# A change to a kernel

A Trainium2 kernel in Tile. Each change is traced through the code before it is run; then its result is given, and at the end why.

## The kernel

This version passes the check below. Parts that the changes do not touch are left out, as marked.

~~~python
import itertools
from contextlib import ExitStack
import concourse.bass as bass
import concourse.tile as tile
from concourse import mybir
from concourse.bass import ds
from concourse.masks import make_identity
from concourse._compat import with_exitstack
# ... lines 9 to 14 stand in the diff
PSUM = bass.MemoryType.PSUM
DRAM = bass.MemoryType.DRAM
P = 128
J = 17
BIG = 1.0e30
LN_EPS = 1e-5
SB = 4
NC = 4
BINS = P // NC
# ... lines 24 to 63 left out
):
    nc = tc.nc
    N, D = out.shape
    NP = x.shape[0]
    NT = NP // P
    EC = src.shape[1]
    NCH = EC // J
    L, TY, _, _ = Wk.shape
    _, H, RT, HS, _ = Watt.shape
    HP = H // 2
    TG = RT // 16
    TC = TY // NC
    LOW = bins_of_degrees(P * EC / N)
# ... lines 77 to 83 left out
    KO = [sum(GB[:b]) for b in range(NB)]
# ... lines 85 to 88 left out
    PAD = P * EC + P
    STB0 = 4
    NEAR = 64
    assert D == P and H * HS == D and H == 8 and HS == 16 and EC % J == 0 and NP > N and L == 2
    assert max(KB) * H + P <= 512 and max(KB) <= P and min(KB) >= CH and NR >= NP and NB <= P and TY == NC * TC
    WIN = SB * P
    LO, HI = windows_of_types(N, NP - N, TY, WIN)
    WC = max(HI[t] - LO[t] for t in range(TY)) + WIN
# ... lines 97 to 100 left out
    tabs = [dram.tile([NP * RT, 2 * D], F32, name=f"tab{l}") for l in range(L)]
# ... lines 102 to 122 left out
    wkqv = wts.tile([P, 3, TY, D], F32, name="wkqv")
    wq0 = wts.tile([P, TY, D], F32, name="wq0")
    wa = wts.tile([P, TY, D], F32, name="wa")
    bdk = wts.tile([P, RT, 2 * HS], F32, name="bdk")
    bdv = wts.tile([P, RT, 2 * HS], F32, name="bdv")
    prit = wts.tile([P, RT], F32, name="prit")
# ... lines 129 to 135 left out
    def load_edge_weights(l):
        nc.vector.memset(bdk, 0.0)
        nc.vector.memset(bdv, 0.0)
        for h in range(H):
            s = slice(h * HS, (h + 1) * HS)
            c = slice((h % 2) * HS, (h % 2 + 1) * HS)
# ... lines 142 to 144 left out
            (nc.scalar if l else nc.sync).dma_start(prit[s, :],
                                                    pri[l, h:h + 1, :].to_broadcast([HS, RT]))
    def scale_edge_weights():
        first = nc.vector.tensor_scalar(prit, prit, 1.0 / float(HS) ** 0.5, None, op0=ALU.mult)
        nc.vector.tensor_tensor(bdk, bdk, prit.unsqueeze(2).to_broadcast([P, RT, 2 * HS]),
                                op=ALU.mult)
        return first
# ... lines 152 to 192 left out
    on = On()
    def rows(ap, i0, k):
        return ap[i0 * P:(i0 + k) * P, :].rearrange("(i p) d -> p i d", p=P)
    def masked(pool, types, ntb, hT, n):
        for t in types:
            xm = pool.tile([P, SB * P], F32, name="xm", bufs=TC)
            on.vector.scalar_tensor_tensor(xm[:, :n], ntb[:, :n], float(t), hT[:, :n],
                                           op0=ALU.is_equal, op1=ALU.mult)
# ... lines 201 to 206 left out
        some = 2 if len(types) > TC else TC
# ... lines 208 to 221 left out
    def table_block(pool, ps_pool, kT, vT, i, share, bufs, store, w=1):
        for tg in range(TG):
            tt = slice(tg * 16, (tg + 1) * 16)
            st = pool.tile([P, 16, 2 * D], F32, name="st", bufs=bufs)
            for half, (yT, bd) in enumerate(((kT, bdk), (vT, bdv))):
                for hp in range(0, HP, w):
                    pt = ps_pool.tile([P, w, SB * P], F32, name="tb").rearrange(
                        "p b (t c) -> p b t c", t=16)
                    for b in range(w):
                        s = slice((hp + b) * 2 * HS, (hp + b + 1) * 2 * HS)
# ... lines 232 to 234 left out
                    c0 = half * D + hp * 2 * HS
                    to = st[:, :, c0:c0 + w * 2 * HS].rearrange("p t (b c) -> p b t c", b=w)
                    if hp in share:
                        nc.vector.tensor_copy(to, pt)
                    else:
                        stream[nc.scalar] = nc.scalar.copy(to, pt)
                yield
            store(tg, st)
    prep = ctx.enter_context(ExitStack())
    pp = prep.enter_context(tc.tile_pool(name="prep", bufs=1))
    pp2 = prep.enter_context(tc.tile_pool(name="prep2", bufs=2))
    pps = prep.enter_context(tc.tile_pool(name="prep_ps", bufs=1, space=PSUM))
    dsti = pp.tile([P, EC], I32, name="dsti")
    srci = pp.tile([P, EC], I32, name="srci")
    eti = pp.tile([P, EC], I32, name="eti")
    kvi = pp.tile([P, EC], I32, name="kvi")
    nxt = pp.tile([P, 1], I32, name="nxt")
    nti = pp.tile([P, NT], I32, name="nti")
    ntr = pp.tile([NT, P], I32, name="ntr")
    nc.sync.dma_start(ntr, ntype.rearrange("(i p) -> i p", p=P))
    nc.sync.dma_start(dsti, dst[0:P])
    nc.sync.dma_start(nxt, dst[1:P + 1, 0:1])
    nc.sync.dma_start(srci, src)
    nc.sync.dma_start(eti, etype)
# ... lines 259 to 265 left out
    colf = pp.tile([P, P], F32, name="colf")
    rowf = pp.tile([P, 1], F32, name="rowf")
    nc.gpsimd.iota(colf, pattern=[[1, P]], base=0, channel_multiplier=0,
                   allow_small_or_imprecise_dtypes=True)
    nc.gpsimd.iota(rowf, pattern=[[0, 1]], base=0, channel_multiplier=1,
# ... lines 271 to 275 left out
    tp = prep.enter_context(tc.tile_pool(name="tp", bufs=2))
    tnb = prep.enter_context(tc.tile_pool(name="tnb", bufs=7, space=PSUM))
    base_t = pp.tile([P, 2, TY], F32, name="base_t")
    for t in range(TY):
        nc.gpsimd.memset(base_t[:, 0, t:t + 1], float(LO[t]))
        nc.gpsimd.memset(base_t[:, 1, t:t + 1], float(HI[t] - LO[t]))
    caps = pp.tile([P, BINS], F32, name="caps")
    rooms = [P * sum(1 for k in OWN_SLOTS if j == BINS - 1 or k >= LOW + BINS - 1 - j)
             for j in range(BINS)]
# ... lines 285 to 290 stand in the diff
    nc.vector.tensor_copy(ntrf, ntr)
    nt_ps = pps.tile([P, NT], F32, name="ps")
    nc.tensor.transpose(nt_ps, ntrf, ident[:NT, :NT])
    above = pp.tile([P, P], F32, name="above")
    nc.vector.tensor_scalar(above, colf, rowf, None, op0=ALU.is_gt)
    above_b = pp.tile([P, P], BF16, name="above_b")
    nc.vector.tensor_copy(above_b, above)
    upto_b = pp.tile([P, P], BF16, name="upto_b")
# ... lines 299 to 301 left out
    ntf = pp.tile([P, NT], F32, name="ntf")
    nc.vector.tensor_copy(ntf, nt_ps)
    ty1 = tp.tile([P, TY, NT], BF16, name="ty1", tag="st", bufs=STB0)
    nc.vector.tensor_tensor(ty1, ntf.unsqueeze(1).to_broadcast([P, TY, NT]),
                            colf[:, :TY].unsqueeze(2).to_broadcast([P, TY, NT]), op=ALU.is_equal)
    ty1f = ty1.rearrange("p t i -> p (t i)")
    sums_t = tp.tile([P, 4, wide], F32, name="sums_t", tag="st", bufs=STB0)
    cnt_t, run_t, at_t, got_t = (sums_t[:, i] for i in range(4))
    ones = pp.tile([P, P], F32, name="ones")
    nc.vector.memset(ones, 1.0)
    colb = pp.tile([P, P], BF16, name="colb")
    nc.vector.tensor_copy(colb, colf)
    below = pp.tile([P, P], F32, name="below")
    nc.vector.tensor_scalar(below, colf, rowf, None, op0=ALU.is_lt)
    c_pss = [tnb.tile([P, SB * P], F32, name="tb") for _ in range(2)]
    b_pss = [tnb.tile([P, SB * P], F32, name="tb") for _ in range(2)]
    for m, pss in ((ones_b, c_pss), (upto_b, b_pss)):
        for h, ps in enumerate(pss):
# ... lines 320 to 326 stand in the diff
        nc.vector.tensor_tensor(at_t[:, h * half:(h + 1) * half],
                                run_t[:, h * half:(h + 1) * half], b_pss[h][:, :half], op=ALU.add)
    nc.vector.tensor_tensor(got_t, at_t, ty1f, op=ALU.mult)
    place = pp.tile([P, NT], F32, name="place")
    nc.vector.tensor_reduce(place, got_t.rearrange("p (t i) -> p i t", t=TY), axis=AX.X, op=ALU.add)
    placei = pp.tile([P, NT], I32, name="placei")
    nc.vector.tensor_copy(placei, place)
# ... lines 334 to 360 stand in the diff
    nc.vector.scalar_tensor_tensor(inv, inv2[:, 0], float(P), inv2[:, 1], op0=ALU.mult, op1=ALU.add)
    def spans(t):
        end = min(-(-(HI[t] + WIN) // P), NT)
        return LO[t] // P, end, (LO[t + 1] if t + 1 < TY else NT * P) // P
    XB = max(spans(t)[1] - (spans(t - 1)[1] if t else spans(t)[0]) for t in range(TY))
    fetched = []
    def fetch(t):
        old = spans(t - 1)[1] if t else spans(t)[0]
        n = spans(t)[1] - old
        xg = tp.tile([P, XB, D], F32, name="xg", bufs=2) if n else None
        for i in range(n):
            nc.gpsimd.indirect_dma_start(
                out=xg[:, i, :], out_offset=None, in_=x,
                in_offset=bass.IndirectOffsetOnAxis(ap=inv[:, old + i:old + i + 1], axis=0))
        fetched.append(xg)
    fetch(0)
    falls = pp.tile([P, EC], F32, name="falls", tag="lo")
    nc.vector.tensor_tensor(falls[:, :EC - 1], dsti[:, :EC - 1], dsti[:, 1:], op=ALU.is_gt)
    nc.vector.tensor_tensor(falls[:, EC - 1:], dsti[:, EC - 1:], nxt, op=ALU.is_gt)
    nfalls = pp.tile([P, 2], F32, name="nfalls")
    nc.vector.tensor_reduce(nfalls[:, 0:1], falls, axis=AX.X, op=ALU.add)
    lowest = pp.tile([P, 1], F32, name="lowest")
    nc.vector.tensor_copy(lowest, dsti[:, 0:1])
    nc.vector.tensor_scalar(nfalls[:, 1:2], dsti[:, EC - 1:], lowest, None, op0=ALU.subtract)
    nc.vector.tensor_scalar(nfalls[:, 1:2], nfalls[:, 1:2], float(NEAR), None, op0=ALU.is_ge)
    nc.vector.tensor_tensor(nfalls[:, 0:1], nfalls[:, 0:1], nfalls[:, 1:2], op=ALU.max)
    nf_ps = pps.tile([P, 1], F32, name="ps")
    nc.tensor.matmul(nf_ps, ones, nfalls[:, 0:1], start=True, stop=True)
# ... lines 389 to 425 stand in the diff
        nc.sync.dma_start(sk, skip[l:l + 1, :].to_broadcast([P, TY]))
# ... lines 427 to 432 stand in the diff
        tot = pp.tile([P, NT], F32, name="tot")
        yield
        nc.vector.tensor_copy(tot, tot_ps)
        pre_ps = pps.tile([P, NT], F32, name="ps")
        nc.tensor.matmul(pre_ps, above, deg, start=True, stop=True)
        ptr = pp.tile([P, NT], F32, name="ptr")
        yield
        nc.vector.tensor_tensor_scan(ptr, ones[:, :NT], tot, 0.0, op0=ALU.mult, op1=ALU.add)
        nc.vector.tensor_tensor(ptr, ptr, tot, op=ALU.subtract)
# ... lines 442 to 444 left out
    def degrees_any(got):
        loi = pp.tile([P, EC], I32, name="loi", tag="lo")
        hii = pp.tile([P, EC], I32, name="hii", tag="srci")
        lob = pp.tile([P, EC], BF16, name="lob", tag="eti")
        hib = pp.tile([P, EC], BF16, name="hib", tag="onehot")
        nc.vector.tensor_single_scalar(loi, dsti, P - 1, op=ALU.bitwise_and)
        nc.vector.tensor_single_scalar(hii, dsti, 7, op=ALU.arith_shift_right)
# ... lines 452 to 454 left out
        for c in range(NCH):
            cols = slice(c * J, (c + 1) * J)
            ol = tp.tile([P, J, P], BF16, name="ol", tag="st", bufs=STB0)
            oh = tp.tile([P, J, NT], BF16, name="oh", tag="st", bufs=STB0)
            nc.vector.tensor_tensor(ol, lob[:, cols].unsqueeze(2).to_broadcast([P, J, P]),
                                    colb.unsqueeze(1).to_broadcast([P, J, P]), op=ALU.is_equal)
            nc.vector.tensor_tensor(oh, hib[:, cols].unsqueeze(2).to_broadcast([P, J, NT]),
                                    colb[:, :NT].unsqueeze(1).to_broadcast([P, J, NT]),
                                    op=ALU.is_equal)
            for j in range(J):
                nc.tensor.matmul(deg_ps, ol[:, j, :], oh[:, j, :],
                                 start=(c == 0 and j == 0), stop=(c == NCH - 1 and j == J - 1))
# ... lines 467 to 493 stand in the diff
                colf.unsqueeze(1).to_broadcast([P, SB, P]), op=ALU.is_equal)
            oh = pp2.tile([P, SB, NT], BF16, name="oh", tag="rh", bufs=1)
            nc.vector.tensor_tensor(
                oh, at[:, 1, sl].unsqueeze(2).to_broadcast([P, SB, NT]),
                colf[:, :NT].unsqueeze(1).to_broadcast([P, SB, NT]), op=ALU.is_equal)
# ... lines 499 to 505 stand in the diff
            c0, ol, ov = counted.pop(0)
            for c in range(SB):
                for i in range(2):
# ... lines 509 to 526 stand in the diff
        nc.vector.tensor_copy(deg, deg_ps)
        nc.vector.tensor_tensor(deg_far, deg_far, deg, op=ALU.subtract)
        nc.vector.scalar_tensor_tensor(deg, deg_far, far, deg, op0=ALU.mult, op1=ALU.add)
        yield from ordered(got, deg)
    unsorted = nc.values_load(nfi[0:1, 0:1], min_val=0, max_val=P * EC)
    cnt = dram.tile([NP + P, 1], I32, name="cnt")
    order = dram.tile([P * EC, 2], I32, name="order")
    with tc.If(unsorted > 0):
        found = []
        for _ in degrees_any(found):
            pass
        ptr = found[0][1]
# ... lines 539 to 541 left out
        with tc.For_i(0, EC, 1) as j:
            pair = pp.tile([P, 2], I32, name="pair")
            nc.vector.tensor_copy(pair[:, 0:1], dsti[:, ds(j, 1)])
            nc.vector.tensor_copy(pair[:, 1:2], kvi[:, ds(j, 1)])
            df = pp.tile([P, 1], F32, name="df")
            nc.vector.tensor_copy(df, pair[:, 0:1])
            c0 = pp.tile([P, 1], I32, name="c0")
            nc.gpsimd.indirect_dma_start(
                out=c0, out_offset=None, in_=cnt[:],
                in_offset=bass.IndirectOffsetOnAxis(ap=pair[:, 0:1], axis=0))
            dr_ps = pps.tile([P, P], F32, name="ps")
            nc.tensor.transpose(dr_ps, df.to_broadcast([P, P]), ident)
            same = pp.tile([P, P], F32, name="same")
            nc.vector.tensor_scalar(same, dr_ps, df, None, op0=ALU.is_equal)
            prior = pp.tile([P, P], F32, name="prior")
            nc.vector.tensor_tensor(prior, same, below, op=ALU.mult)
            n_same = pp.tile([P, 1], F32, name="n_same")
            nc.vector.tensor_reduce(n_same, same, axis=AX.X, op=ALU.add)
            n_prior = pp.tile([P, 1], F32, name="n_prior")
            nc.vector.tensor_reduce(n_prior, prior, axis=AX.X, op=ALU.add)
            c0f = pp.tile([P, 1], F32, name="c0f")
            nc.vector.tensor_copy(c0f, c0)
# ... lines 564 to 568 left out
            nc.vector.tensor_scalar(last, n_prior, 1.0, n_same, op0=ALU.add, op1=ALU.is_equal)
            spare = pp.tile([P, 1], F32, name="spare")
            nc.vector.tensor_scalar(spare, rowf, float(NP), None, op0=ALU.add)
            nc.vector.tensor_tensor(df, df, spare, op=ALU.subtract)
# ... lines 573 to 575 left out
            nc.gpsimd.indirect_dma_start(
                out=cnt[:], out_offset=bass.IndirectOffsetOnAxis(ap=to[:, 0:1], axis=0),
                in_=c1, in_offset=None)
            nc.gpsimd.indirect_dma_start(
                out=order[:], out_offset=bass.IndirectOffsetOnAxis(ap=pos[:, 0:1], axis=0),
                in_=pair, in_offset=None)
        both = tp.tile([P, EC, 2], I32, name="both", tag="st", bufs=STB0)
        nc.sync.dma_start(both, order.rearrange("(p j) c -> p j c", p=P))
        nc.vector.tensor_copy(dsti, both[:, :, 0])
        nc.vector.tensor_copy(kvi, both[:, :, 1])
    nc.sync.dma_start(kvs[:P * EC, 0].rearrange("(p j) -> p j", p=P), kvi)
    nc.sync.dma_start(kvs[P * EC:, :], zrow)
    for r in range(N * RT, NP * RT, P):
        n = min(P, NP * RT - r)
        nc.sync.dma_start(tabs[1][r:r + n, :], zeros[:n])
    with tc.manual_schedule(engines={mybir.EngineType.Pool, *engines}):
        def rank_order():
            found = []
            yield from degrees(found)
            deg, ptr = found[0]
            real = pp.tile([P, NT], F32, name="real")
            nc.vector.tensor_scalar(real, nodef, float(N), None, op0=ALU.is_lt)
            nc.vector.tensor_tensor(deg, deg, real, op=ALU.mult)
            clsi = pp.tile([P, NT], I32, name="clsi")
            nc.vector.tensor_single_scalar(clsi, nti, TC.bit_length() - 1,
                                           op=ALU.arith_shift_right)
            key = pp.tile([P, NT], F32, name="key")
            nc.vector.tensor_scalar(key, deg, float(LOW), 0.0, op0=ALU.subtract, op1=ALU.max)
            nc.vector.tensor_scalar(key, key, float(BINS - 1), float(BINS - 1),
                                    op0=ALU.min, op1=ALU.subtract)
            nc.vector.scalar_tensor_tensor(key, clsi, float(BINS), key,
                                           op0=ALU.mult, op1=ALU.subtract)
            none = pp.tile([P, NT], F32, name="none")
            nc.vector.tensor_scalar(none, real, -1.0, -float(NR + P), op0=ALU.add, op1=ALU.mult)
            nc.vector.tensor_tensor(key, key, none, op=ALU.add)
            def keys_of(i0, k):
                oc = pp2.tile([P, SB, P], BF16, name="keys", tag="oc")
                nc.vector.tensor_tensor(
                    oc[:, :k], key[:, i0:i0 + k].unsqueeze(2).to_broadcast([P, k, P]),
                    colf.unsqueeze(1).to_broadcast([P, k, P]), op=ALU.is_equal)
# ... lines 616 to 627 left out
            sums = pp.tile([P, 4, P], F32, name="keysums")
            many, upto, placed, limits = (sums[:, i] for i in range(4))
            def classes(of):
                return of.rearrange("p (c j) -> p c j", c=NC)
# ... lines 632 to 637 left out
            nc.vector.tensor_tensor(classes(placed)[:, :, 1:], classes(upto)[:, :, 1:],
                                    classes(upto)[:, :, :BINS - 1], op=ALU.subtract)
            nc.vector.scalar_tensor_tensor(limits, cls, float(CB * P), upto,
# ... lines 641 to 644 left out
            parti = pp2.tile([P, 2, P], I32, name="parti", tag="rl", bufs=1)
            nc.vector.tensor_single_scalar(parti[:, 0], placedi, P - 1, op=ALU.bitwise_and)
            nc.vector.tensor_tensor(parti[:, 1], placedi, parti[:, 0], op=ALU.subtract)
            minus = pp.tile([P, P], BF16, name="minus")
            nc.vector.tensor_scalar(minus, parti[:, 0], is_row[:, 0:1], None, op0=ALU.mult)
            nc.vector.scalar_tensor_tensor(minus, parti[:, 1], is_row[:, 1:2], minus,
# ... lines 651 to 653 left out
            nc.vector.tensor_tensor(past.rearrange("p j c -> p c j"), classes(many),
                                    classes(placed), op=ALU.subtract)
# ... lines 656 to 658 left out
            nc.vector.tensor_scalar(full, upto[:, P - 1:P], float(MB * P), None, op0=ALU.is_gt)
# ... lines 660 to 662 left out
            nc.vector.tensor_tensor(pastf, upto, pastf, op=ALU.subtract)
            shifts = placed
            nc.vector.scalar_tensor_tensor(classes(shifts), past.rearrange("p j c -> p c j"),
                                           float(MIXED0), classes(limits),
                                           op0=ALU.add, op1=ALU.subtract)
# ... lines 668 to 672 left out
            for i0, k in superblocks(NT):
# ... lines 674 to 685 left out
                nc.vector.tensor_reduce(here, oc[:, :k].rearrange("p k c -> p c k"), axis=AX.X,
                                        op=ALU.add)
                was, seen = seen, pp2.tile([P, P], BF16, name="seen")
# ... lines 689 to 692 left out
                for got, what in ((move, shifts), (room, limits)):
                    to = pp2.tile([P, SB, P], F32, name="rl", bufs=1)
                    nc.vector.tensor_tensor(to[:, :k], oc[:, :k],
                                            what.unsqueeze(1).to_broadcast([P, k, P]), op=ALU.mult)
                    nc.vector.tensor_reduce(got[:, i0:i0 + k], to[:, :k], axis=AX.X, op=ALU.add)
                    yield
                to = pp2.tile([P, SB, P], F32, name="rl", bufs=1)
                nc.vector.tensor_tensor(to[:, :k], oc[:, :k], c_ps[:, :k], op=ALU.mult)
                nc.vector.tensor_reduce(rank[:, i0:i0 + k], to[:, :k], axis=AX.X, op=ALU.add)
# ... lines 702 to 705 left out
            nc.vector.tensor_tensor(rank, rank, nodef, op=ALU.subtract)
# ... lines 707 to 711 left out
            nc.vector.tensor_single_scalar(parts[:, 0], ranki, P - 1, op=ALU.bitwise_and)
# ... lines 713 to 717 left out
            for c, what in enumerate((ptr, deg, nti)):
# ... lines 719 to 721 left out
            for i0, k in superblocks(NT):
                sl = slice(i0, i0 + k)
                ol = pp2.tile([P, SB, P], F32, name="rl", bufs=1)
                nc.vector.tensor_tensor(
                    ol[:, :k], partf[:, 0, sl].unsqueeze(2).to_broadcast([P, k, P]),
                    colf.unsqueeze(1).to_broadcast([P, k, P]), op=ALU.is_equal)
                oh = pp2.tile([P, SB, NB], F32, name="rh", bufs=1)
                nc.vector.tensor_tensor(
                    oh[:, :k], partf[:, 1, sl].unsqueeze(2).to_broadcast([P, k, NB]),
                    colf[:, :NB].unsqueeze(1).to_broadcast([P, k, NB]), op=ALU.is_equal)
                ov = pp2.tile([P, SB, 4, NB], F32, name="rv", bufs=1)
                nc.vector.tensor_tensor(
                    ov[:, :k], oh[:, :k].unsqueeze(2).to_broadcast([P, k, 4, NB]),
                    say[:, sl].unsqueeze(3).to_broadcast([P, k, 4, NB]), op=ALU.mult)
# ... lines 736 to 744 left out
            nc.vector.tensor_scalar(nonempty, degr, 0.0, None, op0=ALU.is_gt)
            gap = pp.tile([P, NB], F32, name="gap")
            nc.vector.tensor_scalar(gap, meta[:, 0], 0.0, float(NP + 1),
                                    op0=ALU.is_equal, op1=ALU.mult)
            nc.vector.tensor_tensor(meta[:, 0], meta[:, 0], gap, op=ALU.add)
            nc.vector.tensor_scalar(node, meta[:, 0], -1.0, None, op0=ALU.add)
            for tg in range(TG):
                nc.vector.tensor_scalar(row2[:, tg], meta[:, 0], float(TG), float(tg - TG),
                                        op0=ALU.mult, op1=ALU.add)
            some = pp.tile([P, NB], I32, name="some")
            nc.vector.tensor_scalar(some, meta[:, 0], -1.0, float(NP - 1),
# ... lines 756 to 762 left out
            yield "gathers"
            rest_at = []
            beside = limits_of(meta, full, rest_at)
            stored = []
            for i0, k in superblocks(NB):
                for b in range(i0, i0 + k):
                    nc.gpsimd.indirect_dma_start(
                        out=ell[:, KO[b]:KO[b] + (OWN if b == TOP else KB[b])], out_offset=None,
                        in_=kvs[:],
                        in_offset=bass.IndirectOffsetOnAxis(ap=start[:, b:b + 1], axis=0))
                    nc.vector.tensor_scalar(neg[:, NO[b]:NO[b] + KB[b]], colf[:, :KB[b]],
# ... lines 774 to 782 stand in the diff
                        out=xr[:, i, :], out_offset=None, in_=x,
                        in_offset=bass.IndirectOffsetOnAxis(ap=some[:, i0 + i:i0 + i + 1], axis=0))
                    if i % 2 or i == k - 1:
                        next(beside, None)
                        yield "gathers"
                stored.append((rows(xrd, i0, k), xr[:, :k]))
                if i0 <= TOP < i0 + k:
                    for _ in beside:
                        pass
# ... lines 792 to 798 stand in the diff
            nc.vector.tensor_scalar(past[:, 0:1], degr[:, TOP:TOP + 1], float(OWN), 0.0,
                                    op0=ALU.subtract, op1=ALU.max)
            many = pp.tile([P, 1], I32, name="many_rows")
            nc.vector.tensor_scalar(many, past[:, 0:1], float(REST - 1), None, op0=ALU.add)
            nc.vector.tensor_single_scalar(many, many, REST.bit_length() - 1,
                                           op=ALU.arith_shift_right)
            nc.vector.tensor_copy(past[:, 1:2], many)
            row_ps = pps.tile([P, 2], F32, name="ps")
# ... lines 807 to 809 left out
            ends = pp.tile([P, 2], F32, name="row_ends")
            nc.vector.tensor_copy(ends[:, 0:1], row_ps[:, 0:1])
            nc.vector.tensor_tensor(ends[:, 1:2], ends[:, 0:1], past[:, 1:2], op=ALU.add)
            crowd = pp.tile([P, 1], F32, name="crowd")
            nc.vector.tensor_scalar(crowd, row_ps[:, 1:2], float(P), None, op0=ALU.is_gt)
            nc.vector.tensor_scalar(rows_of, colf, ends[:, 0:1], None, op0=ALU.is_ge)
            nc.vector.scalar_tensor_tensor(rows_of, colf, ends[:, 1:2], rows_of,
                                           op0=ALU.is_lt, op1=ALU.mult)
            say = pp.tile([P, 2], F32, name="say_rows")
            nc.vector.tensor_scalar(say[:, 0:1], ends[:, 0:1], -float(REST), float(OWN),
                                    op0=ALU.mult, op1=ALU.add)
            nc.vector.tensor_tensor(say[:, 0:1], say[:, 0:1], meta[:, 1, TOP:TOP + 1], op=ALU.add)
            nc.vector.tensor_copy(say[:, 1:2], ends[:, 0:1])
# ... lines 823 to 830 left out
            at = pp.tile([P, 1], I32, name="rest_at")
            nc.vector.scalar_tensor_tensor(at, rowf, float(REST), got[:, 0:1],
                                           op0=ALU.mult, op1=ALU.add)
            rest_at.append(at)
            nc.vector.tensor_tensor(got[:, 1:2], rowf, got[:, 1:2], op=ALU.subtract)
            nc.vector.tensor_scalar(nth, colf[:, :RK], got[:, 1:2], None, op0=ALU.is_equal)
            yield
            onehot = pp.tile([P, NB, TY], F32, name="onehot")
            nc.vector.tensor_tensor(onehot, meta[:, 3].unsqueeze(2).to_broadcast([P, NB, TY]),
                                    colf[:, :TY].unsqueeze(1).to_broadcast([P, NB, TY]),
                                    op=ALU.is_equal)
            for l in range(L):
                sk = sks[l]
                oa = pp.tile([P, NB, TY], F32, name="oa", tag="srci")
                nc.vector.tensor_tensor(oa, onehot, sk.unsqueeze(1).to_broadcast([P, NB, TY]),
                                        op=ALU.mult)
                nc.vector.tensor_reduce(alpha[:, l], oa, axis=AX.X, op=ALU.add)
# ... lines 848 to 852 left out
            for b in range(NB):
                nc.vector.memset(room[:, b:b + 1], float(KB[b]))
# ... lines 855 to 857 left out
            nc.vector.tensor_tensor(room, degr, room, op=ALU.is_gt)
            nc.vector.tensor_reduce(two[:, 0:1], room, axis=AX.X, op=ALU.max)
            nc.vector.tensor_tensor(two[:, 0:1], two[:, 0:1], full, op=ALU.max)
            nc.vector.tensor_tensor(two[:, 0:1], two[:, 0:1], crowd, op=ALU.max)
            nc.vector.tensor_reduce(two[:, 1:2], degr, axis=AX.X, op=ALU.max)
# ... lines 863 to 866 left out
            nc.vector.tensor_reduce(most, two_ps, axis=AX.X, op=ALU.max)
# ... lines 868 to 870 left out
            nc.vector.tensor_tensor(over, mt_ps[:, 0:1], odd[0:1, :], op=ALU.max)
# ... lines 872 to 874 left out
        held = {}
        def first0(got):
            n = spans(0)[1]
            assert HI[0] == 0 and HI[1] <= WIN == n * P
            xg = fetched.pop(0)
            hT, kT, vT = (tp.tile([P, w], F32, name=name)
# ... lines 881 to 883 left out
            for i0, k in ((0, 1), (1, n - 1)):
                sl = slice(i0 * P, (i0 + k) * P)
                tr = tnb.tile([P, SB * P], F32, name="tb")
                for i in range(k):
                    nc.tensor.transpose(tr[:, i * P:(i + 1) * P], xg[:, i0 + i, :], ident)
                nc.scalar.copy(hT[:, sl], tr[:, :k * P])
                if i0:
                    yield
                for i, (yT, copy) in enumerate(((kT, nc.scalar.copy), (vT, nc.vector.tensor_copy))):
                    ps = tnb.tile([P, SB * P], F32, name="tb")
                    nc.tensor.matmul(ps[:, :k * P], wkqv[:, i, 0, :], hT[:, sl], start=True, stop=True)
                    put = copy(yT[:, sl], ps[:, :k * P])
# ... lines 896 to 901 stand in the diff
            n = b1 - old
            xg = fetched.pop(0)
            at = nc.values_load(shift_t[0:1, t:t + 1], engines=engines, min_val=0,
                                max_val=HI[t] - LO[t],
                                skip_runtime_bounds_check_because="held between 0 and the most")
            yield
            hT, kT, vT = (tp.tile([P, w], F32, name=name)
                          for name, w in (("hT", WB * P), ("kT", WC), ("vT", WC)))
            if t + 1 < TY and HI[t + 1] - LO[t] > WIN:
                for yT in (kT, vT):
                    nc.gpsimd.memset(yT[:, WIN:HI[t + 1] - LO[t]], 0.0)
            was = spans(t - 1)[0] * P
            for to, of, end in ((hT, held[0], old * P), (kT, held[1], HI[t]),
                                (vT, held[2], HI[t])):
                nc.vector.tensor_copy(to[:, :end - LO[t]], of[:, LO[t] - was:end - was])
            yield
            for i0 in range(0, n, SB):
                k = min(SB, n - i0)
                tr = tnb.tile([P, SB * P], F32, name="tb")
                for i in range(k):
                    nc.tensor.transpose(tr[:, i * P:(i + 1) * P], xg[:, i0 + i, :], ident)
                c0 = (old - b0 + i0) * P
                nc.scalar.copy(hT[:, c0:c0 + k * P], tr[:, :k * P])
                yield
            if b1 == NT and (b1 - b0) * P < HI[t] - LO[t] + WIN:
                nc.vector.memset(hT[:, (b1 - b0) * P:], 0.0)
            for i, yT in enumerate((kT, vT)):
                ps = tnb.tile([P, SB * P], F32, name="tb")
                nc.tensor.matmul(ps, wkqv[:, i, t, :], hT[:, ds(at, WIN)], start=True, stop=True)
                yield
                if i:
                    nc.vector.tensor_copy(yT[:, ds(at, WIN)], ps)
                else:
                    nc.scalar.copy(yT[:, ds(at, WIN)], ps)
# ... lines 936 to 941 left out
        def put0(st, tg, b):
            put = nc.gpsimd.indirect_dma_start(
                out=tabs[0].rearrange("(n t) c -> n (t c)", t=16),
                out_offset=bass.IndirectOffsetOnAxis(ap=rows1[:, tg, b:b + 1], axis=0),
                in_=st.rearrange("p t c -> p (t c)"), in_offset=None,
                bounds_check=NP * TG - 1, oob_is_err=False)
            for other in tables0:
                tc.declare_no_dep(put.ins, other.ins, reason="rows of other nodes")
# ... lines 950 to 954 left out
        for t in range(TY):
            b0, _, b1 = spans(t)
            beside = linears0(got, t + 1) if t + 1 < TY else iter(())
            if not t:
                beside = itertools.chain(first, beside)
            if t + 2 < TY:
                fetch(t + 2)
            for b in range(b0, b1):
                def store(tg, st, b=b):
                    put0(st, tg, b)
                share = (1, 3) if b == 0 or stage in ("gathers", "done") else ()
                for half, _ in enumerate(table_block(tp, tnb, *got[t], b - b0, share, STB0, store)):
# ... lines 967 to 974 left out
    def arm(fast):
# ... lines 976 to 981 left out
        ep = ctx2.enter_context(tc.tile_pool(name="ep", bufs=2))
# ... lines 983 to 988 left out
        if fast:
            mixed = [(NC * CB + i0, k, range(TY)) for i0, k in superblocks(MB)]
# ... lines 991 to 998 left out
        else:
            sbs = [(i0, k, range(TY)) for i0, k in superblocks(NB)]
# ... lines 1001 to 1007 left out
        def old_rows(of, i0, k):
            hr = npl.tile([P, SB, D], F32, name="hr", bufs=3 if fast else 1)
            nc.sync.dma_start(hr[:, :k], rows(of, i0, k))
            return hr
        def q_rows(ps, k, q):
            qT = npl.tile([P, SB * P], F32, name="qT", tag="th")
            on.scalar.copy(qT[:, :k * P], ps[:, :k * P])
# ... lines 1015 to 1017 left out
            on.scalar.copy(q, tq[:, :k * P].rearrange("p (i d) -> p i d", i=k))
# ... lines 1019 to 1028 left out
        def queries1(got, i0, k, types):
            hq = ep.tile([P, SB, 2, D], F32, name="hq", tag="st", bufs=STB)
# ... lines 1031 to 1033 left out
        def edges(l):
# ... lines 1035 to 1040 left out
            def tick(n):
# ... lines 1042 to 1046 left out
                for of in (work, pieces):
                    if of:
                        w = of[0]
                        w[2] += w[1] * n
                        while w[2] >= 1.0:
                            w[2] -= 1.0
                            if next(w[0], of) is of:
                                of.pop(0)
                                break
            def rush(of, gen):
                while any(w[0] is gen for w in of):
                    for _ in of.pop(0)[0]:
                        pass
            def leave():
                for r in results:
                    r[0] -= 1
                if results and results[0][0] <= 0:
                    put_out(*results.pop(0)[1])
            def slots(s):
                return sum(GB[b] for b in range(sbs[s][0], sbs[s][0] + sbs[s][1]))
            def query(s, i):
                if l == 0:
                    return got[s][0][:, i, :], None
                pair = tps.tile([P, 2, SB * P], F32, name="tb")
                nc.scalar.copy(pair[:, 1, :D], got[s][0][:, i, :])
                return pair[:, 1, :D], pair
            def moved(pair, by, what, to):
# ... lines 1074 to 1077 left out
                nc.scalar.copy(to, ps)
            def finished(s, i, chunks, kvt, a, pair, sums, den):
# ... lines 1080 to 1093 left out
                on.vector.tensor_reduce(m, av.rearrange("p k h -> p h k"), axis=AX.X, op=ALU.max)
                yield
                on.vector.tensor_tensor(av, av, m.unsqueeze(1).to_broadcast([P, K, H]),
                                        op=ALU.subtract)
# ... lines 1098 to 1107 left out
                on.vector.tensor_reduce(den[:, i, :], w.rearrange("p k h -> p h k"),
                                        axis=AX.X, op=ALU.add)
# ... lines 1110 to 1127 left out
                if rest is not None:
# ... lines 1129 to 1132 left out
                    on.vector.tensor_reduce(wr, wk.rearrange("p r c -> p c r"), axis=AX.X,
# ... lines 1134 to 1143 left out
                on.vector.tensor_reduce(sums[:, i, :], acc.rearrange("p k c -> p c k"),
                                        axis=AX.X, op=ALU.add)
                if rest is not None:
                    on.vector.tensor_tensor(sums[:, i, :], sums[:, i, :], rest[:, 2, :D],
                                            op=ALU.add)
                if i == k - 1:
                    spread(work, nodes(l, *sbs[s], sums, den, *got[s][1:], lambda gen: table(s, gen)),
# ... lines 1151 to 1168 left out
            for s, (i0, k, types) in enumerate(sbs):
# ... lines 1170 to 1174 left out
                sums = ep.tile([P, SB, D], F32, name="sums")
                den = ep.tile([P, SB, H], F32, name="den")
                for i in range(k):
# ... lines 1178 to 1194 left out
                    for j0, j1 in chunks:
# ... lines 1196 to 1198 left out
                        for j in range(j0, j1):
                            at = KO[b] + j
                            get = nc.gpsimd.indirect_dma_start(
                                out=kv[:, j - j0, :], out_offset=None, in_=tabs[l][:],
                                in_offset=bass.IndirectOffsetOnAxis(ap=ell[:, at:at + 1], axis=0))
                            if at % PAUSES == 0:
                                pause = ep.tile([P, PAUSES, 2, SB * H], BF16, name="pause", bufs=1)
                            for half in range(2):
                                nc.gpsimd.memset(pause[:, at % PAUSES, half], 0.0)
                            if l == 1:
                                for put in puts:
                                    tc.add_manual_dep(
# ... lines 1211 to 1213 left out
                                        reason="rows of the table")
# ... lines 1215 to 1219 left out
                        of = kv[:, 2, :D] if rest else q
                        stream[nc.vector] = nc.vector.tensor_tensor(
                            kk, kk, of.unsqueeze(1).to_broadcast([P, c, D]), op=ALU.mult)
# ... lines 1223 to 1226 left out
                        nc.vector.tensor_reduce(to, kk.rearrange("p k (h d) -> p k h d", h=H),
                                                axis=AX.X, op=ALU.add)
# ... lines 1229 to 1243 left out
                    before = finished(s, i, chunks, kvt, a, pair, sums, den)
# ... lines 1245 to 1247 left out
            while results:
                put_out(*results.pop(0)[1])
            while work or pieces or late:
                if late and not pieces:
                    later()
                for of in (work, pieces, pieces, pieces):
                    if of and next(of[0][0], of) is of:
                        of.pop(0)
            while results:
                put_out(*results.pop(0)[1])
# ... lines 1258 to 1272 left out
        def rstd_of(mv, k):
# ... lines 1274 to 1278 left out
            on.scalar.activation(rs[:, :k], rs[:, :k], AF.Exp, scale=-0.5)
# ... lines 1280 to 1297 left out
        def nodes(l, i0, k, types, sums, den, ntb, hr, table):
# ... lines 1299 to 1301 left out
            hag = yield from normalized(sums, den, i0, k)
# ... lines 1303 to 1309 left out
            on.scalar.activation(th[:, :n], y[:, :n], AF.Tanh, scale=0.5)
            hb = npl.tile([P, SB, D], F32, name="hb")
            for i in range(k):
                on.scalar.activation(hb[:, i, :], hr[:, i, :], AF.Copy,
                                     scale=beta[:, l, i0 + i:i0 + i + 1])
# ... lines 1315 to 1330 left out
            for i in range(k):
                on.vector.scalar_tensor_tensor(hs[:, i, :], hs[:, i, :], mv[:, i, 0:1], gt[:, l],
                                               op0=ALU.subtract, op1=ALU.mult)
# ... lines 1334 to 1342 left out
            if not last:
                if fast and i0 == sbs[0][0]:
                    scale_edge_weights()
                if fast and len(types) > TC:
                    h2 = npl.tile([P, SB * P], F32, name="h2", tag="hb")
                    on.scalar.copy(h2[:, :n], hT[:, :n])
# ... lines 1349 to 1351 left out
                    for js in ((0, 1), (2,)):
                        outs += [nps.tile([P, SB * P], F32, name="nb") for _ in js]
                        for t0 in range(0, TY, 2):
                            xms = list(masked(npl, types[t0:t0 + 2], ntb, h2, n))
                            yield
                            for t, xm in xms:
                                for j in js:
                                    on.tensor.matmul(outs[j][:, :n], wkqv[:, j, t, :], xm[:, :n],
                                                     start=(t == 0), stop=(t == TY - 1))
# ... lines 1361 to 1455 left out
        def edges_any(l):
            with tc.tile_pool(name="sp", bufs=1) as sp:
# ... lines 1458 to 1476 left out
                with tc.For_i(0, rounds, 1):
                    for b in range(NB):
# ... lines 1479 to 1492 left out
                        nc.vector.tensor_reduce(a, kv[:, :D].rearrange("p (h d) -> p h d", h=H),
                                                axis=AX.X, op=ALU.add)
# ... lines 1495 to 1599 left out
~~~

## The check

Each version is built for the chip and then run in the instruction-level simulator with its race detector on. The run must end, and the outputs must be finite and agree with the reference within bounds. A version can fail by a data race, a semaphore race, a deadlock, NaN or inf, wrong values, a read of memory that it has not written, or a refusal by the build. The simulator fills memory that was never written with NaN and refuses most reads of bytes that still belong to an earlier tile. Tile gives a tile its slot at its first write; tiles of one tag take their slots in the order in which the code first writes them, while other ready work may be reordered; a deadlock over slots is found when the kernel is built.

## Change 1, to the kernel above

~~~diff
--- before.py
+++ after.py
@@ -9,6 +9,7 @@
 F32 = mybir.dt.float32
 BF16 = mybir.dt.bfloat16
 I32 = mybir.dt.int32
+U32 = mybir.dt.uint32
 AF = mybir.ActivationFunctionType
 ALU = mybir.AluOpType
 AX = mybir.AxisListType
@@ -285,6 +286,12 @@
     for j in range(BINS):
         if j == 0 or rooms[j] != rooms[j - 1]:
             nc.gpsimd.memset(caps[:, j:], float(rooms[j]))
+    deg_far = pp.tile([P, NT], F32, name="deg_far")
+    nc.gpsimd.memset(deg_far, 0.0)
+    zrow = pp.tile([P, 1], I32, name="zrow")
+    nc.gpsimd.memset(zrow, 0)
+    zeros = pp.tile([P, 2 * D], F32, name="zeros")
+    nc.gpsimd.memset(zeros, 0.0)
     wide = TY * NT
     half = wide // 2
     ntrf = pp.tile([NT, P], F32, name="ntrf")
@@ -320,7 +327,7 @@
             nc.tensor.matmul(ps[:, :half], m, ty1f[:, h * half:(h + 1) * half],
                              start=True, stop=True)
     nc.vector.tensor_copy(cnt_t[:, :half], c_pss[0][:, :half])
-    nc.scalar.copy(cnt_t[:, half:], c_pss[1][:, :half])
+    nc.vector.tensor_copy(cnt_t[:, half:], c_pss[1][:, :half])
     nc.vector.tensor_tensor_scan(run_t, ones[:, 0:1].to_broadcast([P, wide]), cnt_t, 0.0,
                                  op0=ALU.mult, op1=ALU.add)
     for h in range(2):
@@ -334,27 +341,24 @@
     placep = pp.tile([P, 2, NT], I32, name="placep")
     nc.vector.tensor_single_scalar(placep[:, 1], placei, 7, op=ALU.arith_shift_right)
     nc.vector.tensor_single_scalar(placep[:, 0], placei, P - 1, op=ALU.bitwise_and)
-    placeb = pp.tile([P, 2, NT], BF16, name="placeb")
-    nc.vector.tensor_copy(placeb, placep)
+    placeb = pp.tile([P, NT], BF16, name="placeb")
+    nc.vector.tensor_copy(placeb, placep[:, 1])
+    placef = pp.tile([P, NT], F32, name="placef")
+    nc.vector.tensor_copy(placef, placep[:, 0])
     row1 = tp.tile([P, NT, P], BF16, name="row1", tag="st", bufs=STB0)
-    col1 = tp.tile([P, NT, 3, NT], BF16, name="col1", tag="st", bufs=STB0)
+    col1 = tp.tile([P, NT, 2, NT], BF16, name="col1", tag="st", bufs=STB0)
     inv_ps = pps.tile([P, 2, NT], F32, name="ps")
-    sort_cuts = [slice(0, 17), slice(17, 34), slice(34, NT)]
-    for sl in sort_cuts:
+    for i0 in range(0, NT, 17):
+        sl = slice(i0, min(i0 + 17, NT))
         k = sl.stop - sl.start
-        nc.vector.tensor_tensor(col1[:, sl, 2], placeb[:, 1, sl].unsqueeze(2).to_broadcast([P, k, NT]),
+        nc.vector.tensor_tensor(col1[:, sl, 1], placeb[:, sl].unsqueeze(2).to_broadcast([P, k, NT]),
                                 colb[:, :NT].unsqueeze(1).to_broadcast([P, k, NT]), op=ALU.is_equal)
-        nc.gpsimd.tensor_tensor(col1[:, sl, 0], col1[:, sl, 2],
+        nc.vector.tensor_tensor(col1[:, sl, 0], col1[:, sl, 1],
                                 colb[:, sl].unsqueeze(2).to_broadcast([P, k, NT]), op=ALU.mult)
-        nc.scalar.activation(col1[:, sl, 1], col1[:, sl, 2], AF.Copy, scale=rowf)
-    for i0, i1 in ((0, 17), (17, 34), (34, 43), (43, NT)):
-        sl, k = slice(i0, i1), i1 - i0
-        nc.vector.tensor_tensor(
-            row1[:, sl], placeb[:, 0, sl].unsqueeze(2).to_broadcast([P, k, P]),
-            colb.unsqueeze(1).to_broadcast([P, k, P]), op=ALU.is_equal)
-        for i in range(i0, i1):
-            nc.tensor.matmul(inv_ps, row1[:, i], col1[:, i, 0:2], start=(i == 0), stop=(i == NT - 1))
-    nc.vector.scalar_tensor_tensor(kvi, srci, float(RT), eti, op0=ALU.mult, op1=ALU.add)
+        nc.vector.tensor_scalar(col1[:, sl, 1], col1[:, sl, 1], rowf, None, op0=ALU.mult)
+        for i in range(sl.start, sl.stop):
+            nc.vector.tensor_scalar(row1[:, i], colb, placef[:, i:i + 1], None, op0=ALU.is_equal)
+            nc.tensor.matmul(inv_ps, row1[:, i], col1[:, i], start=(i == 0), stop=(i == NT - 1))
     inv2 = pp.tile([P, 2, NT], F32, name="inv2")
     nc.vector.tensor_copy(inv2, inv_ps)
     inv = pp.tile([P, NT], I32, name="inv")
@@ -389,37 +393,17 @@
     rows1 = pp.tile([P, TG, NT], I32, name="rows1")
     for tg in range(TG):
         nc.vector.tensor_scalar(rows1[:, tg], inv, float(TG), float(tg), op0=ALU.mult, op1=ALU.add)
+    nc.vector.scalar_tensor_tensor(kvi, srci, float(RT), eti, op0=ALU.mult, op1=ALU.add)
+    first_t = pp.tile([P, 2, TY], F32, name="first_t")
+    odd_t = pp.tile([P, 2, TY], F32, name="odd_t")
+    runs, cnts = (of.rearrange("p (t i) -> p t i", t=TY) for of in (run_t, cnt_t))
+    nc.vector.tensor_tensor(first_t[:, 0], runs[:, :, 0], cnts[:, :, 0], op=ALU.subtract)
+    nc.vector.tensor_tensor(odd_t[:, 1], runs[:, :, NT - 1], first_t[:, 0], op=ALU.subtract)
+    scale_edge_weights()
     nfi = pp.tile([1, 1], I32, name="nfi")
     nc.vector.tensor_copy(nfi, nf_ps[0:1, :])
     far = pp.tile([P, 1], F32, name="far")
-    nc.vector.tensor_scalar(far, nf_ps, 1.0, None, op0=ALU.min)
-    scale_edge_weights()
-    first_t = pp.tile([P, 2, TY], F32, name="first_t")
-    firsts = [of.rearrange("p (t i) -> p t i", t=TY)[:, :, 0] for of in (run_t, cnt_t)]
-    nc.vector.tensor_tensor(first_t[:, 0], firsts[0], firsts[1], op=ALU.subtract)
-    nc.vector.tensor_tensor(first_t[:, 0], first_t[:, 0], base_t[:, 0], op=ALU.subtract)
-    nc.vector.tensor_scalar(first_t[:, 1], first_t[:, 0], 0.0, None, op0=ALU.max)
-    nc.vector.tensor_tensor(first_t[:, 1], first_t[:, 1], base_t[:, 1], op=ALU.min)
-    shift_t = pp.tile([P, TY], I32, name="shift_t")
-    nc.vector.tensor_copy(shift_t, first_t[:, 1])
-    odd_t = pp.tile([P, 2, TY], F32, name="odd_t")
-    nc.vector.tensor_tensor(odd_t[:, 0], first_t[:, 0], first_t[:, 1], op=ALU.not_equal)
-    nc.vector.tensor_reduce(odd_t[:, 1], cnt_t.rearrange("p (t i) -> p t i", t=TY),
-                            axis=AX.X, op=ALU.add)
-    nc.vector.tensor_scalar(odd_t[:, 1], odd_t[:, 1], float(WIN), None, op0=ALU.is_gt)
-    odd = pp.tile([P, 1], F32, name="odd")
-    nc.vector.tensor_reduce(odd, odd_t.rearrange("p a t -> p (a t)"), axis=AX.X, op=ALU.max)
-    nc.vector.tensor_copy(nti, ntf)
-    is_row = pp.tile([P, 2], F32, name="is_row")
-    for i in range(2):
-        nc.vector.tensor_scalar(is_row[:, i:i + 1], rowf, float(i), -1.0, op0=ALU.is_equal,
-                                op1=ALU.mult)
-    deg_far = pp.tile([P, NT], F32, name="deg_far")
-    nc.vector.memset(deg_far, 0.0)
-    zrow = pp.tile([P, 1], I32, name="zrow")
-    nc.vector.memset(zrow, 0)
-    zeros = pp.tile([P, 2 * D], F32, name="zeros")
-    prepared = nc.vector.memset(zeros, 0.0)
+    prepared = nc.vector.tensor_scalar(far, nf_ps, 1.0, None, op0=ALU.min)
     sks = []
     for l in range(L):
         sk = pp2.tile([P, TY], F32, name="sk")
@@ -427,6 +411,21 @@
         nc.scalar.activation(sk, sk, AF.Sigmoid)
         sks.append(sk)
     prep_order.close()
+    shift_t = pp.tile([P, TY], I32, name="shift_t")
+    odd = pp.tile([P, 1], F32, name="odd")
+    is_row = pp.tile([P, 2], F32, name="is_row")
+    def settled():
+        nc.vector.tensor_tensor(first_t[:, 0], first_t[:, 0], base_t[:, 0], op=ALU.subtract)
+        nc.vector.tensor_scalar(first_t[:, 1], first_t[:, 0], 0.0, None, op0=ALU.max)
+        nc.vector.tensor_tensor(first_t[:, 1], first_t[:, 1], base_t[:, 1], op=ALU.min)
+        nc.vector.tensor_copy(shift_t, first_t[:, 1])
+        nc.vector.tensor_tensor(odd_t[:, 0], first_t[:, 0], first_t[:, 1], op=ALU.not_equal)
+        nc.vector.tensor_scalar(odd_t[:, 1], odd_t[:, 1], float(WIN), None, op0=ALU.is_gt)
+        nc.vector.tensor_reduce(odd, odd_t.rearrange("p a t -> p (a t)"), axis=AX.X, op=ALU.max)
+        nc.vector.tensor_copy(nti, ntf)
+        for i in range(2):
+            nc.vector.tensor_scalar(is_row[:, i:i + 1], rowf, float(i), -1.0, op0=ALU.is_equal,
+                                    op1=ALU.mult)
     def ordered(got, deg):
         tot_ps = pps.tile([P, NT], F32, name="ps")
         nc.tensor.matmul(tot_ps, ones, deg, start=True, stop=True)
@@ -467,27 +466,38 @@
         nc.vector.tensor_copy(deg_far, deg_ps)
         yield from ordered(got, deg_far)
     def degrees(got):
-        rel = pp.tile([P, EC], F32, name="rel", tag="lo")
-        nc.vector.tensor_scalar(rel, dsti, lowest, None, op0=ALU.subtract)
+        rel = pp.tile([P, EC + NEAR], F32, name="rel", tag="lo")
+        nc.vector.tensor_scalar(rel[:, :EC], dsti, lowest, None, op0=ALU.subtract)
+        nc.vector.tensor_scalar(rel[:, EC:], colf[:, :NEAR], -1.0, float(NEAR - 1),
+                                op0=ALU.mult, op1=ALU.add)
         nid = pp.tile([P, NEAR], I32, name="nid")
-        nc.vector.tensor_scalar(nid, colf[:, :NEAR], lowest, None, op0=ALU.add)
+        nc.vector.tensor_scalar(nid, rel[:, EC:], lowest, None, op0=ALU.add)
         parts = pp.tile([P, 2, NEAR], I32, name="nidparts")
         nc.vector.tensor_single_scalar(parts[:, 0], nid, P - 1, op=ALU.bitwise_and)
         nc.vector.tensor_single_scalar(parts[:, 1], nid, 7, op=ALU.arith_shift_right)
-        at = pp.tile([P, 2, NEAR], F32, name="nidat")
+        sums = pp.tile([P, EC], F32, name="sums", tag="eti")
+        near, ends = sums[:, :NEAR], sums[:, NEAR:2 * NEAR + 1]
+        at = sums[:, 3 * NEAR:5 * NEAR].rearrange("p (a c) -> p a c", a=2)
         nc.vector.tensor_copy(at, parts)
         yield
-        near = pp.tile([P, NEAR], F32, name="near")
-        same = pp.tile([P, EC], BF16, name="same_dst", tag="eti")
+        found = pp.tile([P, NEAR], U32, name="found")
+        for c0 in range(0, NEAR, 8):
+            nc.vector.max_index(found[:, c0:c0 + 8], rel[:, EC + c0:EC + c0 + 8], rel)
+            if c0 % 16:
+                yield
+        nc.vector.tensor_copy(near, found)
+        nc.vector.memset(ends[:, 0:1], float(EC))
+        nc.vector.tensor_tensor_scan(ends[:, 1:], near, near, float(EC), op0=ALU.min, op1=ALU.min)
+        whole = pp.tile([P, NEAR], I32, name="whole")
+        nc.vector.tensor_tensor(whole, ends[:, :NEAR], ends[:, 1:], op=ALU.subtract)
+        part = pp.tile([P, 2, NEAR], I32, name="part")
+        nc.vector.tensor_single_scalar(part[:, 0], whole, P - 1, op=ALU.bitwise_and)
+        nc.vector.tensor_tensor(part[:, 1], whole, part[:, 0], op=ALU.subtract)
+        yield
         deg_ps = pps.tile([P, NT], F32, name="ps")
         counted = []
         def counts(c0):
             sl = slice(c0, c0 + SB)
-            whole = pp2.tile([P, SB], I32, name="whole")
-            nc.vector.tensor_copy(whole, near[:, sl])
-            part = pp2.tile([P, 2, SB], I32, name="part")
-            nc.vector.tensor_single_scalar(part[:, 0], whole, P - 1, op=ALU.bitwise_and)
-            nc.vector.tensor_tensor(part[:, 1], whole, part[:, 0], op=ALU.subtract)
             ol = pp2.tile([P, SB, P], BF16, name="ol", tag="oc")
             nc.vector.tensor_tensor(
                 ol, at[:, 0, sl].unsqueeze(2).to_broadcast([P, SB, P]),
@@ -499,7 +509,7 @@
             ov = pp2.tile([P, 2, SB, NT], BF16, name="ov", tag="ovb")
             for i in range(2):
                 nc.vector.tensor_tensor(ov[:, i], oh,
-                                        part[:, i].unsqueeze(2).to_broadcast([P, SB, NT]),
+                                        part[:, i, sl].unsqueeze(2).to_broadcast([P, SB, NT]),
                                         op=ALU.mult)
             counted.append((c0, ol, ov))
         def summed():
@@ -509,18 +519,10 @@
                     nc.tensor.matmul(deg_ps, ol[:, c], ov[:, i, c], start=(c0 + c + i == 0),
                                      stop=(c0 + c == NEAR - 1 and i == 1))
         for c0 in range(0, NEAR, SB):
-            for c in range(c0, c0 + SB):
-                nc.vector.tensor_scalar(same, rel, float(c), None, op0=ALU.is_equal, op1=ALU.add,
-                                        accum_out=near[:, c:c + 1])
-                if c % 2:
-                    yield
             if counted:
                 summed()
-            if c0 % 8:
-                yield
             counts(c0)
             yield
-        yield
         summed()
         yield
         deg = pp.tile([P, NT], F32, name="deg")
@@ -774,9 +776,9 @@
                                             degr[:, b:b + 1], -BIG, op0=ALU.is_ge, op1=ALU.mult)
                     if (b - i0) % 2 or b == i0 + k - 1:
                         next(beside, None)
-                        yield "gathers"
+                    yield "gathers"
                 if stored:
-                    nc.gpsimd.dma_start(*stored.pop())
+                    nc.sync.dma_start(*stored.pop())
                 xr = tp.tile([P, SB, D], F32, name="xr")
                 for i in range(k):
                     nc.gpsimd.indirect_dma_start(
@@ -792,7 +794,7 @@
                     nc.gpsimd.indirect_dma_start(
                         out=ell[:, KO[TOP] + OWN:KO[TOP] + OWN + REST], out_offset=None, in_=kvs[:],
                         in_offset=bass.IndirectOffsetOnAxis(ap=rest_at[0][:, 0:1], axis=0))
-            nc.gpsimd.dma_start(*stored.pop())
+            nc.sync.dma_start(*stored.pop())
             yield "done"
         def limits_of(meta, full, rest_at):
             past = pp.tile([P, 2], F32, name="past_own")
@@ -896,6 +898,7 @@
                     if i and not i0:
                         behind(put, prepared)
                 yield
+            settled()
         def linears0(got, t):
             b0, b1, _ = spans(t)
             old = spans(t - 1)[1]
~~~

### Trace

1. Hunks in order.
 - `U32` is added.
 - `deg_far`, `zrow`, `zeros` are set by `nc.gpsimd.memset`, earlier than before.
 - The copy of `c_pss[1]` moves from Scalar to Vector.
 - The inverse sort: `placeb` halves, `placef` is new, `col1` has 2 planes instead of 3 (tag "st"), work moves from GpSimd and Scalar to Vector.
 - `kvi`, `first_t`, `odd_t`, `scale_edge_weights` and `far` are reordered; `prepared` is now the write of `far`.
 - `settled()` takes the writes of `shift_t`, `odd`, `nti`, `is_row` and is called at the end of `first0`.
 - `degrees` replaces 64 counting passes by eight `max_index` calls; `rel` grows to `EC + NEAR` (tag "lo"), `sums` takes tag "eti".
 - The node-row stores move from `nc.gpsimd` to `nc.sync`, and a yield becomes more frequent.

2. Memsets. `deg_far` is next written in the far branch (`tensor_copy(deg_far, deg_ps)`) and read after it in `degrees`. `zrow` is read by `kvs[P * EC:, :]`, `zeros` by the `tabs[1]` loop; both reads stand after the new writes. All three tiles are SBUF, which GpSimd may write. Closed by position in the code and Tile's tracked write-to-read order.

3. The copy. `c_pss[1]` is a PSUM tile, `cnt_t` is SBUF; one PSUM input on Vector is legal. `tensor_tensor_scan(run_t, ...)` follows with `cnt_t` as its input. Nothing open.

4. Does the sort keep its meaning? For the chunk 0..16, `col1[:, sl, 1]` is the one-hot of the high part. Plane 0 becomes one-hot times `colb[:, sl]`, that is the column i. Only then is plane 1 multiplied in place by `rowf`. An earlier overwrite would have spoiled plane 0, but the order is mask, plane 0, plane 1. `row1[:, i]` compares `colb` with scalar `placef[:, i:i + 1]`, an fp32 `[P, 1]` operand. The product lands in `inv_ps[P, 2, NT]`, shape `[2, NT]` per matmul, with start only at i = 0 and stop at NT - 1. The read is `inv2[:, 0] * P + inv2[:, 1]`, i * 128 + p. Integers below 128 are exact in BF16. The middle chunk 17..33 and the last, capped by `min(i0 + 17, NT)`, do the same.

5. Slots of "st". `ty1`, `sums_t`, `row1`, `col1` are four tiles on `bufs=STB0` = 4. The later `st` needs `sums_t` released. Its last reads are `runs` and `cnts` in `first_t[:, 0]` and `odd_t[:, 1]`, both before `prep_order.close()`; `settled()` reads only `first_t`, `odd_t`, `base_t`, `ntf`, `rowf`. No held slot results.

6. Are the moved sums equal? `runs` is an inclusive running sum over all types. `runs[..0] - cnts[..0]` is the start of the type; the run at NT - 1 minus that start is the type's count, the old `tensor_reduce`. It is taken before `base_t` is subtracted, which now happens in `settled()`. Correct order.

7. Is anything in `settled()` read before its write? `first0` shows a yield after i0 = 0 (block 0), one after the copy of `hT` for i0 = 1, and one at the end of that pass; the next resume runs `settled()`. `shift_t` is read by `values_load` in `linears0`, and `itertools.chain(first, beside)` exhausts `first` before that body starts. Closed for `shift_t`.

8. `nti` and `is_row` are read in `rank_order` after `yield from degrees(found)`; `odd` later still, in `limits_of`. By count, `degrees` yields once after `at`, four times in the index loop (c0 = 8, 24, 40, 56), once after `part`, sixteen times in counting, once after `summed()`; that is 23, and `ordered` shows two more. So `nti` is read only after at least 25 resumes, against four for `first`. The driver's lines 967 to 974 are left out, so its exact ratio cannot be read; but block 0's tables need `first`'s results, and all of `linears0(got, 1)` must end before t = 1 uses `got[1]`. The printed counts leave a wide margin.

9. The index search. `rel[:, EC:]` is `-colf + 63`: 63, 62, ..., 0. For sorted dst, `rel[:, :EC]` rises from 0. Each call looks for 8 distinct values in all EC + 64 columns, so each value is present at least in the tail, and `found` is fully written over c0 = 0, 8, ..., 56. Taking first occurrences, `near[c]` is the first index of value 63 - c, or at least EC if absent.

10. `ends[0] = EC`; the scan gives min(min(near, state), near), a running minimum capped at EC. c = 0: `ends[1]` is the first index of 63 or EC, so `whole[0]` counts 63. Middle c = 31: `whole` is the first index at or above 33 minus the one at or above 32, the count of 32. Last c = 63: `ends[64]` = 0, so it counts value 0. `nid` is `rel[:, EC:] + lowest`, the same reversed order, so `at[:, a, c]` names the same node. Absent values give 0.

11. Values 64 and up would be miscounted. `nfalls[:, 1:2]` is `is_ge` NEAR, so `far` becomes 1 and `deg_far - deg` times `far` plus `deg` gives `deg_far`; an unsorted list takes that route too. `whole` stays finite there.

12. Buffers of `degrees`. `falls` in "lo" is last read before `nf_ps`; `eti` is last read by the `kvi` line, still ahead. `sums` is cut at 0:64, 64:129 and 192:320, disjoint, so EC must be at least 320. EC's value is in left-out input shapes; nothing printed shows it smaller. `at` is written before `near`, on other columns. `whole`, `found` and `part` add about 1 KiB; `near`, `at` and the small pp2 tiles go.

13. `part[:, i, sl]` is `[P, 4]`, broadcast to `[P, SB, NT]`. Low parts under 128 and multiples of 128 are exact in BF16. The matmuls start at c0 + c + i = 0 and stop at c0 = 60, c = 3, i = 1; one group in `deg_ps`.

14. Stores on `nc.sync`. Plain SBUF-to-DRAM copies with no cast are legal from SP; the Trainium skill says a DMA reading what an earlier one wrote must wait on its completion semaphore, whichever queue issues it. Tile tracks `xr` from the gathers into `rows(xrd, ...)`, so that wait exists. `stored.pop()` precedes the next `xr` tile, so the store is in the code before its slot is wanted again; for its data each store waits only on its gathers, so no cycle appears. The extra yields move only interleaving.

15. `prepared` is a real instruction, and `behind(put, prepared)` still points at an earlier one. `nf_ps` is read by `nfi` and `far` before `tot_ps` can take its slot.

16. No certain fault found. The riskiest new access is the read of `nti` in `rank_order`, now behind `settled()`; `yield from degrees(found)` with its 23 yields keeps it late. Second is the column order of `max_index`, closed by `nid` using the same descending tail. The forecast is that the version passes, with the unseen driver as the remaining doubt.

Verdict before the run: it passes the check (chance of passing: 77 in 100).

### Result

The version passed the check.

## Why change 1 passed

A near version deadlocked:

~~~text
DeadlockException: Deadlock detected!
Tile ol_452 (needed by I-442, BassTileConditionalBlock from kernel.py::537) is waiting for a slot of tag 'st' of pool 'tp' (bufs=4); only 1 of that tag's slots is held (by sums_t_234), but this control-flow block can't start until as many are free as its body uses.
Tile tb_1568 (needed by I-1569, InstMatmult from kernel.py::233) is waiting for a slot of tag 'tb' (without tag= or offset=, a tile's tag is its name) of pool 'tnb' (bufs=7); all of that tag's slots are held by tb_1545, tb_1548, tb_1551, tb_1554, tb_1557, tb_1562, tb_1565.
If the tiles on a line above must be live at the same time, raise bufs= for their tag or give some of them another tag.
[cut]
~~~

From that version to this one:

~~~diff
--- before.py
+++ after.py
@@ -395,4 +395,9 @@
         nc.vector.tensor_scalar(rows1[:, tg], inv, float(TG), float(tg), op0=ALU.mult, op1=ALU.add)
     nc.vector.scalar_tensor_tensor(kvi, srci, float(RT), eti, op0=ALU.mult, op1=ALU.add)
+    first_t = pp.tile([P, 2, TY], F32, name="first_t")
+    odd_t = pp.tile([P, 2, TY], F32, name="odd_t")
+    runs, cnts = (of.rearrange("p (t i) -> p t i", t=TY) for of in (run_t, cnt_t))
+    nc.vector.tensor_tensor(first_t[:, 0], runs[:, :, 0], cnts[:, :, 0], op=ALU.subtract)
+    nc.vector.tensor_tensor(odd_t[:, 1], runs[:, :, NT - 1], first_t[:, 0], op=ALU.subtract)
     scale_edge_weights()
     nfi = pp.tile([1, 1], I32, name="nfi")
@@ -407,19 +412,13 @@
         sks.append(sk)
     prep_order.close()
-    first_t = pp.tile([P, 2, TY], F32, name="first_t")
     shift_t = pp.tile([P, TY], I32, name="shift_t")
     odd = pp.tile([P, 1], F32, name="odd")
     is_row = pp.tile([P, 2], F32, name="is_row")
     def settled():
-        firsts = [of.rearrange("p (t i) -> p t i", t=TY)[:, :, 0] for of in (run_t, cnt_t)]
-        nc.vector.tensor_tensor(first_t[:, 0], firsts[0], firsts[1], op=ALU.subtract)
         nc.vector.tensor_tensor(first_t[:, 0], first_t[:, 0], base_t[:, 0], op=ALU.subtract)
         nc.vector.tensor_scalar(first_t[:, 1], first_t[:, 0], 0.0, None, op0=ALU.max)
         nc.vector.tensor_tensor(first_t[:, 1], first_t[:, 1], base_t[:, 1], op=ALU.min)
         nc.vector.tensor_copy(shift_t, first_t[:, 1])
-        odd_t = pp.tile([P, 2, TY], F32, name="odd_t")
         nc.vector.tensor_tensor(odd_t[:, 0], first_t[:, 0], first_t[:, 1], op=ALU.not_equal)
-        nc.vector.tensor_reduce(odd_t[:, 1], cnt_t.rearrange("p (t i) -> p t i", t=TY),
-                                axis=AX.X, op=ALU.add)
         nc.vector.tensor_scalar(odd_t[:, 1], odd_t[:, 1], float(WIN), None, op0=ALU.is_gt)
         nc.vector.tensor_reduce(odd, odd_t.rearrange("p a t -> p (a t)"), axis=AX.X, op=ALU.max)
~~~

The weakest place is tag "st" of pool `tp`, four slots through `bufs=STB0`. `sums_t` holds one of them until the last read of its views `run_t` and `cnt_t`.

`with tc.If(unsorted > 0)` allocates `ol`, `oh` and `both` under the same tag. It stands in the code ahead of `first0`, which calls `settled()`.

The near version read both views inside `settled()`: `firsts[0]`, `firsts[1]` and the `tensor_reduce` over `cnt_t`. So the block needed the slot of `sums_t` freed, while the release waited for reads placed after the block and, in the `manual_schedule` region, behind block 0's DVE copies into `st`, which take their slots after the block's tiles.

The message names the first half: "only 1 of that tag's slots is held (by sums_t_234), but this control-flow block can't start until as many are free as its body uses". That rule comes from the message. That the late reads kept `sums_t` alive follows from the code. The `tb` line is likely a consequence, since the printed part does not tie it to the block.

The passing version makes those reads in `first_t[:, 0]` and `odd_t[:, 1]`, before `prep_order.close()` and before the block. `settled()` then touches only pp tiles and constants, so `sums_t` can be released first. `runs[:, :, NT - 1]` less the start of the type equals the dropped `tensor_reduce`, so the value survives.

The trace in hindsight. The forecast was right. Step 5 decided it: it lists the last reads of `sums_t` and places them before `prep_order.close()`. It names only the later `st` as the waiter and leaves out the conditional block, which is where the near version stuck; step 16 ranks `nti` and `max_index` as riskier. The clause of step 5 that the later `st` needs `sums_t` released holds through the block: by the message only one of the four slots was held, but tiles of one tag take their slots in the order in which the code first writes them, and it was the block, ahead of the later `st`, that needed this one.

Recounted: 23 yields in `degrees`, 25 with the two printed in `ordered`, and 1024 bytes for `whole`, `found` and `part`.

Step 8 rested on the left-out driver and step 12 on an unprinted EC. The pass settles both for the simulated run, and that the build found space. A chip run is not run.

To carry over. When reads of a rotating-tag tile move into code that runs later, check whether a conditional block in between uses that tag: by the message, it cannot start until as many slots are free as its body uses.
